# A change to a kernel

A Trainium2 kernel in Tile. Each change is traced through the code before it is run; then its result is given, and at the end why.

## The inputs

From the reference program:

~~~python
kernel_name = 'mk_adj_resnorm_d4_adj_512_a36b6e'
~~~

The reference program's inputs, by name, type and shape:

~~~text
x: float32 [2708, 512]
adj: float32 [2708, 2708]
L1_gnn_W_sa: float32 [512, 512]
L1_gnn_a_sa: float32 [1, 1024]
L1_gnn_W_gcnb: float32 [512, 512]
L1_gnn_b_gcnb: float32 [512]
L1_gnn_Wa: float32 [1, 1024]
L1_gnn_ba: float32 [1]
L1_gnn_Wb: float32 [1, 1024]
L1_gnn_bb: float32 [1]
L2_gnn_weight: float32 [4, 512, 512]
L3_gnn_W: float32 [512, 512]
L3_gnn_b: float32 [512]
~~~

## The kernel

This version passes the check below.

~~~python
from contextlib import ExitStack
import concourse.bass as bass
import concourse.tile as tile
from concourse import mybir
from concourse._compat import with_exitstack
from concourse.masks import make_identity
F32 = mybir.dt.float32
BF = mybir.dt.bfloat16
AF = mybir.ActivationFunctionType
ALU = mybir.AluOpType
P = 128
EPS = 1e-5
NH = 1354
KT = 11
RANGES = [(0, 384), (384, 384), (768, 256), (1024, 330)]
RANGES0 = [(768, 256), (0, 384), (384, 384), (1024, 330)]
PLAIN = dict(P1=0, P7=1, P5=2, P6=3, P2=4, P4=5, P3=6)
FIRST = [("11", "B11", "a"), ("12", "B21", "a"), ("11", "B12", "b"), ("12", "B22", "b"),
         ("21", "B11", "c"), ("22", "B21", "c"), ("21", "B12", "d"), ("22", "B22", "d")]
STAT = dict(P1="B11", P7="T3", P5="T1", P6="T2", P2="B21", P4="T4", P3="B22")
MOV = dict(P1="11", P7="s3", P5="21", P6="11", P2="12", P4="22", P3="12")
RING = 44
NTMP = 12
def wt(k):
    return min(P, NH - k * P) if k < KT else P
@with_exitstack
def gnn_kernel(ctx: ExitStack, tc: tile.TileContext, x, adjT, w_sa, a_sa, w_gcn, b_gcn, wab, bab, w_hop, w_out,
               b_out, out):
    nc = tc.nc
    N, D = x.shape
    NT = 2 * KT
    DC = D // P
    HD = D // 2
    assert N == 2 * NH and D == 512
    const = ctx.enter_context(tc.tile_pool(name="const", bufs=1))
    feat = ctx.enter_context(tc.tile_pool(name="feat", bufs=1))
    pool = ctx.enter_context(tc.tile_pool(name="pool", bufs=1))
    small = ctx.enter_context(tc.tile_pool(name="small", bufs=6))
    psum = ctx.enter_context(tc.tile_pool(name="psum", bufs=1, space=bass.MemoryType.PSUM))
    dram = ctx.enter_context(tc.tile_pool(name="dram", bufs=1, space=bass.MemoryType.DRAM))
    ident = const.tile([P, P], F32, name="ident")
    make_identity(nc, ident)
    ones_bf = const.tile([P, P], BF, name="ones_bf")
    nc.vector.memset(ones_bf, 1.0)
    ones_f = const.tile([P, 1], F32, name="ones_f")
    nc.vector.memset(ones_f, 1.0)
    neg_half = const.tile([P, 1], F32, name="neg_half")
    nc.vector.memset(neg_half, -0.5)
    neg_s = const.tile([P, NT], F32, name="neg_s")
    neg_s01 = const.tile([P, NT], F32, name="neg_s01")
    g_col = const.tile([P, NT], F32, name="g_col")
    nc.vector.memset(g_col, 0.0)
    gate_x = const.tile([P, NT, 2], F32, name="gate_x")
    gate = const.tile([P, NT, 2], F32, name="gate")
    rcol = const.tile([P, NT, 2], F32, name="rcol")
    rdeg = const.tile([P, NT], F32, name="rdeg")
    wab_sb = const.tile([P, 2 * DC, 2], F32, name="wab_sb")
    bab_sb = const.tile([P, 2], F32, name="bab_sb")
    vmat = const.tile([P, DC, 4], F32, name="vmat")
    def feature(nm):
        return [dram.tile([wt(t % KT), D], F32, name=f"{nm}{t}", tag=f"{nm}{t}") for t in range(NT)]
    X1, XB, X2, Y0, Y1, Y2, X3 = (feature(nm) for nm in ("X1_", "XB_", "X2_", "Y0_", "Y1_", "Y2_", "X3_"))
    X0 = [x[h * NH + k * P : h * NH + k * P + wt(k), :] for h in range(2) for k in range(KT)]
    OUT = [out[h * NH + k * P : h * NH + k * P + wt(k), :] for h in range(2) for k in range(KT)]
    X2T, X3T, SROW, DROW = ({(R0, h): dram.tile([c, w], F32, name=f"{nm}{R0}_{h}", tag=f"{nm}{R0}_{h}")
                             for R0, w in RANGES for h in range(2)}
                            for nm, c in (("X2T", D), ("X3T", D), ("SR", 2), ("DR", 1)))
    def bcast(src, n):
        return bass.AP(tensor=src.tensor, offset=src.offset, ap=[[0, P], [1, n]])
    def ring_tile(nm):
        return pool.tile([P, 384], F32, name=nm, tag="ring", bufs=RING)
    def tmp(nm):
        return pool.tile([P, 384], F32, name=nm, tag="tmp", bufs=NTMP)
    def trans(nm):
        return pool.tile([P, 384], F32, name=nm, tag="ring", bufs=RING)
    def nat(nm):
        return pool.tile([P, D], F32, name=nm, tag="nat", bufs=7)
    def mask_tile():
        return pool.tile([P, 384], BF, name="mask", tag="mask", bufs=3)
    def bank(nm, shape=None):
        return psum.tile(shape or [P, D], F32, name=nm, tag="x", bufs=8)
    events = []
    def at(pos, fn):
        events.append((pos, len(events), fn))
    X = {}
    def feat_tile(s, k):
        if k < KT:
            return feat.tile([P, HD], F32, name=f"{s}_{k}", tag=f"{s}_{k}")
        return feat.tile([P, HD], F32, name=f"{s}_{k}", tag=f"e{k}_0")
    EXT = {"T3": (1, 0), "T1": (1, 1), "T2": (2, 0), "B21": (2, 1), "T4": (3, 0), "B22": (3, 1)}
    ext = {}
    def ext_tile(s, k):
        if s == "B11":
            return feat.tile([P, HD], F32, name=f"eB{k}", tag=f"eB{k}")
        i, half = EXT[s]
        if (k, i) not in ext:
            ext[k, i] = feat.tile([P, D], F32, name=f"e{k}_{i}", tag=f"e{k}_{i}")
        return ext[k, i][:, half * HD : (half + 1) * HD]
    def load_w(src, k):
        ts = []
        for c in range(DC):
            t = feat.tile([P, D], F32, name=f"w{k}_{c}", tag=f"e{k}_{c}")
            nc.scalar.dma_start(out=t, in_=src[c * P : (c + 1) * P, :])
            ts.append(t)
        return ts
    def new_x(s, k):
        X[s, k] = feat_tile(s, k) if k < KT else ext_tile(s, k)
        return X[s, k]
    b12 = {}
    def x_sums(k):
        w = wt(k)
        b = b12.pop(k)
        b11, b21, b22 = (X[s, k] for s in ("B11", "B21", "B22"))
        for d, i, j in (("T1", b, b11), ("T2", b22, "T1"), ("T4", b21, "T2"), ("T3", b22, b)):
            j = X[j, k] if isinstance(j, str) else j
            o = b if d == "T3" and ("B12", k) in X else new_x(d, k)
            nc.vector.tensor_tensor(o[:w], i[:w], j[:w], ALU.subtract)
        X.pop(("B12", k), None)
    def b12_tile(k):
        b12[k] = pool.tile([P, HD], F32, name="b12", tag="b12", bufs=3)
        return b12[k]
    def x_source(src, k):
        if k < KT:
            lo, hi = src[k], src[KT + k]
        else:
            e = (k - KT) * P
            lo, hi = src[0][e : e + P, :], src[0][HD + e : HD + e + P, :]
        return lo[:, :HD], lo[:, HD:], hi[:, :HD], hi[:, HD:]
    def x_load(src, k, s, eng):
        w = wt(k)
        q = x_source(src, k)[("B11", "B12", "B21", "B22").index(s)]
        t = b12_tile(k) if s == "B12" else new_x(s, k)
        eng.dma_start(out=t[:w], in_=q)
    def next_x(base, src, direct, sums=0.95, halves=0.50):
        for k in range(KT):
            late = (k * P) >= RANGES[-1][0]
            q = nc.gpsimd
            f = k / KT
            if not late:
                at(base - 5.8 + f, lambda k=k: x_load(src, k, "B11", q))
                at(base - 1.8 + f, lambda k=k: x_load(src, k, "B21", q))
                at(base - 0.8 + f, lambda k=k: x_load(src, k, "B22", q))
                at(base - 0.8 + f, lambda k=k: x_load(src, k, "B12", q))
                at(base - 0.4 + f, lambda k=k: x_sums(k))
            else:
                at(base + halves + 0.05 * (k - 8), lambda k=k: x_load(src, k, "B21", q))
                at(base + halves + 0.01 + 0.05 * (k - 8), lambda k=k: x_load(src, k, "B22", q))
                if not direct:
                    at(base + 0.3 + 0.1 * (k - 8), lambda k=k: x_load(src, k, "B11", q))
                    at(base + 0.31 + 0.1 * (k - 8), lambda k=k: x_load(src, k, "B12", q))
                at(base + sums + 0.03 * (k - 8), lambda k=k: x_sums(k))
    def next_ext(base, src):
        for k in (KT, KT + 1):
            def go(k=k):
                ext.clear() if k == KT else None
                for s in ("B11",):
                    x_load([src], k, s, nc.scalar)
            at(base + 0.2, go)
            def rest(k=k):
                for s in ("B22", "B12", "B21"):
                    x_load([src], k, s, nc.scalar)
                x_sums(k)
            at(base + 1.05 + 0.2 * (k - KT), rest)
    def sweep(base, nk, ranges, prep=None, extra=None, done=None, evac=None, ext_src=None, lead=0.0, first=False,
              late=None, sums=False):
        A, spare = {}, {}
        for r, (R0, n) in enumerate(ranges):
            plain = first and r == 0
            pb = base + 7 * r - plain
            ph = PLAIN
            ks = range(nk)
            def load(ij, k, R0=R0, n=n, r=r, plain=plain):
                hi, hj = int(ij[0]) - 1, int(ij[1]) - 1
                w = wt(k)
                if plain and ij == "22" and k >= KT - 8:
                    i = k - (KT - 8)
                    if i % 2 == 0:
                        spare[i // 2] = feat.tile([P, D], F32, name="aw", tag=f"e{KT + 1}_{i // 2}")
                    t = spare[i // 2][:, i % 2 * HD : i % 2 * HD + n]
                else:
                    t = ring_tile("a" + ij)
                if k < KT:
                    j0 = hj * NH + k * P
                    src = adjT[j0 : j0 + w, hi * NH + R0 : hi * NH + R0 + n]
                else:
                    e = hj * HD + (k - KT) * P
                    src = ext_src[R0, hi][e : e + P, :]
                nc.sync.dma_start(out=t[:w, :n], in_=src)
                A[r, ij, k] = t
            def prepare(ij, k, r=r, R0=R0, n=n):
                prep(r, R0, n, int(ij[0]) - 1, int(ij[1]) - 1, k, A[r, ij, k])
            def comb(dst, a, b, op, k, n=n, r=r, R0=R0):
                w = wt(k)
                if dst == "s3":
                    A[r, "s3", k] = ring_tile("s3")
                nc.vector.tensor_tensor(A[r, dst, k][:w, :n], A[r, a, k][:w, :n], A[r, b, k][:w, :n], op)
                if sums and (dst, a) in (("21", "21"), ("12", "12")):
                    add_run(R0, int(dst == "21"), n, w, A[r, dst, k])
            when = {"11": (-1.0, 1.0), "21": (-0.4, 1.0), "22": (0.5, 1.0), "12": (2.4, 1.0)}
            cw = {"s3": 0.3, "s1": 1.1, "s2": 2.1, "s4": 5.05}
            pw = {ij: (p + 0.3, f) for ij, (p, f) in when.items()}
            if plain:
                when = {"11": (-4.0, 0.2), "12": (-3.8, 0.2), "21": (-2.4, 0.4), "22": (-1.6, 0.4)}
                pw = {"11": (-0.9, 0.6), "12": (-0.3, 0.6), "21": (1.5, 1.5), "22": (3.0, 1.5)}
            for ij in ("11", "21", "22", "12"):
                for k in ks:
                    p, f = when[ij]
                    at(pb + p - lead + f * k / nk, lambda ij=ij, k=k, load=load: load(ij, k))
                    if prep is not None and k < KT:
                        p, f = pw[ij]
                        at(pb + p + f * k / nk, lambda ij=ij, k=k, prepare=prepare: prepare(ij, k))
            for k in ks if not plain else ():
                f = 0.75 * k / nk
                at(pb + cw["s3"] + f, lambda k=k, comb=comb: comb("s3", "11", "21", ALU.subtract, k))
                at(pb + cw["s1"] + f, lambda k=k, comb=comb: comb("21", "21", "22", ALU.add, k))
                at(pb + cw["s2"] + f, lambda k=k, comb=comb: comb("11", "21", "11", ALU.subtract, k))
                at(pb + cw["s4"] + f, lambda k=k, comb=comb: comb("12", "12", "11", ALU.subtract, k))
            B = {}
            def step(p, k, k0, k1, B=B, n=n, r=r):
                home, start = {"P1": ("u", 1), "P6": ("u", 0), "P7": ("c", 1), "P4": ("c", 0), "P5": ("d", 1),
                               "P3": ("d", 0), "P2": ("a", 1)}[p]
                w = wt(k)
                for c in range(2):
                    if k == k0 and start:
                        B[home, c] = bank("acc" + home)
                    nc.tensor.matmul(B[home, c][:, :n], X[STAT[p], k][:w, c * P : (c + 1) * P],
                                     A[r, MOV[p], k][:w, :n], start=bool(start and k == k0), stop=k == k1,
                                     skip_group_check=True)
            def plain_step(i, k, B=B, n=n, r=r):
                ij, st, home = FIRST[i]
                w = wt(k)
                for c in range(2):
                    if k == 0 and i % 2 == 0:
                        B[home, c] = bank("acc" + home)
                    nc.tensor.matmul(B[home, c][:, :n], X[st, k][:w, c * P : (c + 1) * P], A[r, ij, k][:w, :n],
                                     start=i % 2 == 0 and k == 0, stop=i % 2 == 1 and k == nk - 1)
            if plain:
                for i in range(8):
                    for k in ks:
                        at(pb + i + k / nk, lambda i=i, k=k, step=plain_step: step(i, k))
            for p, i in ph.items() if not plain else ():
                order = list(ks)
                pos = {k: i + k / nk for k in ks}
                if p == "P1" and r == 0 and late is not None:
                    order = [k for k in ks if not 8 <= k < KT] + [8, 9, 10]
                    pos.update({k: i + j / nk for j, k in enumerate(order)})
                    pos.update({k: i + late + 0.05 * (k - 8) for k in (8, 9, 10)})
                for k in ks:
                    at(pb + pos[k], lambda p=p, k=k, step=step, o=order: step(p, k, o[0], o[-1]))
            T = {}
            C = {}
            def copy_out(nm, home, T=T, B=B, n=n):
                for c in range(2):
                    T[nm, c] = tmp(nm)
                    nc.scalar.copy(T[nm, c][:, :n], B[home, c][:, :n])
            def add(nm, t, other, h, e, T=T, B=B, C=C, n=n):
                for c in range(2):
                    o = B[other, c] if len(other) == 1 else T[other, c]
                    d = T[t, c] if nm == t else tmp(nm)
                    nc.vector.tensor_tensor(d[:, :n], T[t, c][:, :n], o[:, :n], ALU.add)
                    T[nm, c] = d
                    if h is not None:
                        C[h, 2 * e + c] = d
            e = 1.02
            if plain:
                def whole(home, h, e, C=C, B=B, n=n):
                    for c in range(2):
                        C[h, 2 * e + c] = tmp("C")
                        nc.scalar.copy(C[h, 2 * e + c][:, :n], B[home, c][:, :n])
                for i, (home, h, e) in enumerate((("a", 0, 0), ("b", 0, 1), ("c", 1, 0), ("d", 1, 1))):
                    at(pb + 2 * i + 2.02, lambda a=(home, h, e), f=whole: f(*a))
            else:
                at(pb + ph["P1"] + e + (late or 0 if r == 0 else 0), lambda f=copy_out: f("P1c", "u"))
                at(pb + ph["P7"] + e, lambda f=copy_out: f("W", "c"))
                at(pb + ph["P5"] + e, lambda f=add: f("W", "W", "d", None, None))
                at(pb + ph["P6"] + e, lambda f=copy_out: f("U2", "u"))
                at(pb + ph["P6"] + e + 0.02, lambda f=add: f("W", "W", "U2", 1, 1))
                at(pb + ph["P2"] + e, lambda f=add: f("P1c", "P1c", "a", 0, 0))
                at(pb + ph["P4"] + e, lambda f=add: f("C21", "U2", "c", 1, 0))
                at(pb + ph["P3"] + e, lambda f=add: f("U2", "U2", "d", 0, 1))
            if extra is not None:
                extra(pb, r, R0, n, A)
            for h in (1, 0):
                ts = list(range(R0 // P, (R0 + n + P - 1) // P))
                last = r == len(ranges) - 1
                p0 = pb + (6.08 if h else 7.06) if not plain else pb + (8.08 if h else 4.08)
                done(p0, 0.12 if last and not h else 0.3, last, R0, n, h, C,
                     [(h * KT + k, k * P - R0, wt(k)) for k in ts])
    def layernorm(dsts, y, w, on_scalar=False):
        st = small.tile([P, 6], F32, name="st")
        nc.vector.bn_stats(st[:w], y[:w])
        mv = small.tile([P, 2], F32, name="mv")
        nc.vector.bn_aggr(mv[:w], st[:w])
        rstd = small.tile([P, 2], F32, name="rstd")
        nc.vector.tensor_scalar(rstd[:w, 0:1], mv[:w, 1:2], EPS, None, ALU.add)
        nc.gpsimd.tensor_tensor(rstd[:w, 1:2], rstd[:w, 0:1], neg_half[:w], ALU.pow)
        if on_scalar:
            nc.vector.scalar_tensor_tensor(rstd[:w, 0:1], mv[:w, 0:1], -1.0, rstd[:w, 1:2], ALU.mult, ALU.mult)
        for d, c0, c1 in dsts:
            if on_scalar:
                nc.scalar.activation(d[:w], y[:w, c0:c1], AF.Identity, bias=rstd[:w, 0:1], scale=rstd[:w, 1:2])
                continue
            nc.vector.tensor_scalar(d[:w], y[:w, c0:c1], mv[:w, 0:1], rstd[:w, 1:2], ALU.subtract, ALU.mult)
    def targets(t, direct, nm):
        if direct:
            k = t % KT
            return [(new_x("B11", k), 0, HD), (b12_tile(k), HD, D)]
        o = nat(nm)
        return [(o, 0, D)]
    def store(dst, dsts, w):
        for d, c0, c1 in dsts:
            nc.gpsimd.dma_start(out=dst[:, c0:c1], in_=d[:w])
    def cols(dsts, c):
        for d, c0, c1 in dsts:
            if c0 <= c * P < c1:
                return d[:, c * P - c0 : (c + 1) * P - c0]
    def untranspose(C, h, lo, w):
        ps = bank("ps_n")
        for c in range(DC):
            nc.tensor.transpose(ps[:w, c * P : (c + 1) * P], C[h, c][:, lo : lo + w], ident)
        return ps
    def transposed(dsts, w):
        ps = bank("ps_t", [P, DC, P])
        for c in range(DC):
            nc.tensor.transpose(ps[:, c, :w], cols(dsts, c)[:w], ident[:w, :w])
        t = pool.tile([P, DC, P], F32, name="xT", tag="xT", bufs=2)
        nc.scalar.copy(t[:, :, :w], ps[:, :, :w])
        return t
    def dense(lhs, wts, w):
        ps = bank("ps_d")
        for c in range(DC):
            nc.tensor.matmul(ps[:w], lhs(c), wts[c], start=c == 0, stop=c == DC - 1)
        return ps
    def fetch(src, nm="ld"):
        t = nat(nm)
        nc.sync.dma_start(out=t[: src.shape[0]], in_=src)
        return t
    def store_T(dst, xT, lo, w):
        nc.gpsimd.dma_start(out=dst[:, lo : lo + w].rearrange("(c p) i -> p c i", p=P), in_=xT[:, :, :w])
    S = [28.0 * s for s in range(8)]
    row, run, rd = {}, {}, {}
    cnt = {}
    def tiles_of(R0, n):
        return list(range(R0 // P, (R0 + n + P - 1) // P))
    def count_tile(R0, n, h, i, t=None, on_vector=False):
        w = wt(i % KT)
        if t is None:
            t = trans("cl")
            j0 = (i // KT) * NH + (i % KT) * P
            nc.sync.dma_start(out=t[:w, :n], in_=adjT[j0 : j0 + w, h * NH + R0 : h * NH + R0 + n])
        m = mask_tile()
        if on_vector:
            nc.vector.tensor_scalar(m[:w, :n], t[:w, :n], 0.0, None, ALU.is_gt)
        else:
            nc.scalar.activation(m[:w, :n], t[:w, :n], AF.Sign)
            nc.scalar.activation(m[:w, :n], m[:w, :n], AF.Relu)
        if i == 0:
            cnt[h] = bank("cnt", [P, 4])
        for j, q in enumerate(tiles_of(R0, n)):
            wq = wt(q)
            nc.tensor.matmul(cnt[h][:wq, j : j + 1], m[:w, q * P - R0 : q * P - R0 + wq], ones_bf[:w, 0:1],
                             start=i == 0 and j == 0, stop=i == NT - 1, skip_group_check=True)
    def count_row(R0, n, h):
        ts = tiles_of(R0, n)
        r = small.tile([P, 2, 4], F32, name="r", bufs=2)
        ps = cnt.pop(h)
        pr = bank("pr")
        if wt(ts[-1]) < P:
            nc.vector.memset(r[:, 0, :], 1.0)
        for j, q in enumerate(ts):
            nc.vector.tensor_scalar(r[: wt(q), 0, j : j + 1], ps[: wt(q), j : j + 1], 1.0, None, ALU.max)
        m = len(ts)
        nc.gpsimd.tensor_tensor(r[:, 1, :m], r[:, 0, :m], neg_half.to_broadcast([P, m]), ALU.pow)
        for j, q in enumerate(ts):
            w = wt(q)
            nc.tensor.transpose(pr[:, q * P - R0 : q * P - R0 + w], r[:w, 1, j : j + 1].to_broadcast([w, P]),
                                ident[:w, :w])
        row[R0, h] = ring_tile("row")
        nc.scalar.copy(row[R0, h][:, :n], pr[:, :n])
    def add_run(R0, h, n, w, t):
        if (R0, h) not in run:
            run[R0, h] = ring_tile("run")
            nc.vector.tensor_copy(run[R0, h][:, :n], t[:, :n])
        else:
            nc.vector.tensor_tensor(run[R0, h][:w, :n], run[R0, h][:w, :n], t[:w, :n], ALU.add)
    def prep0(r, R0, n, h, hj, k, a):
        w = wt(k)
        t = trans("s")
        nc.vector.scalar_tensor_tensor(t[:w, :n], a[:w, :n], 0.0, row[R0, h][:w, :n], ALU.is_gt, ALU.mult)
        nc.vector.tensor_tensor(a[:w, :n], a[:w, :n], t[:w, :n], ALU.add)
        if r == 0:
            add_run(R0, h, n, w, a)
    def run_sums(R0, n, h, after, quarters=True):
        ps = bank("rs", [P, 4])
        t = run[R0, h] if h and quarters else run.pop((R0, h))
        if quarters and h == 0:
            o = run.pop((R0, 1))
            nc.vector.tensor_tensor(t[:, :n], t[:, :n], o[:, :n], ALU.add)
        ts = list(range(R0 // P, (R0 + n + P - 1) // P))
        for i, k in enumerate(ts):
            nc.tensor.matmul(ps[: wt(k), i : i + 1], t[:, k * P - R0 : k * P - R0 + wt(k)], ones_f, start=True,
                             stop=True)
        r = small.tile([P, 4], F32, name="rd", bufs=4)
        for i, k in enumerate(ts):
            after(r[: wt(k), i : i + 1], ps[: wt(k), i : i + 1], h * KT + k, wt(k))
            rd[h * KT + k] = r[:, i : i + 1]
    def extra0(pb, r, R0, n, A):
        if r == 0:
            for h in range(2):
                for i in range(NT):
                    q = f"{h + 1}{i // KT + 1}"
                    at(pb + (-3.7 + 0.05 * i if h == 0 else 0.2 + 0.05 * i),
                       lambda h=h, i=i, q=q: count_tile(R0, n, h, i, A[0, q, i % KT], h == 0))
                at(pb + (-2.0 if h == 0 else 1.4), lambda h=h: count_row(R0, n, h))
        if r + 1 < len(RANGES0):
            R1, n1 = RANGES0[r + 1]
            for h, p in ((0, 1.0), (1, 3.8)):
                for i in range(NT):
                    at(pb + p + 2.5 * i / NT, lambda i=i, h=h: count_tile(R1, n1, h, i))
                at(pb + p + 2.55, lambda h=h: count_row(R1, n1, h))
        def inverse(o, s, t, w):
            nc.vector.reciprocal(o, s)
        at(pb + (6.0 if r else 2.5), lambda: run_sums(R0, n, 0, inverse, r > 0))
        at(pb + (2.6 if r else 4.9), lambda: run_sums(R0, n, 1, inverse, r > 0))
    def done0(p0, dp, last, R0, n, h, C, tiles):
        for i, (t, lo, w) in enumerate(tiles):
            got = {}
            def a(t=t, got=got):
                got["x"] = fetch(X0[t])
            def b(t=t, lo=lo, w=w, got=got):
                ps = untranspose(C, h, lo, w)
                y = got["x"]
                nc.vector.scalar_tensor_tensor(y[:w], ps[:w], rd[t][:w], y[:w], ALU.mult, ALU.add)
                o = targets(t, last and not h, "o")
                layernorm(o, y, w, not last)
                store(X1[t], o, w)
                got["o"] = o
            def c(w=w, got=got):
                got["xT"] = transposed(got["o"], w)
            def d(t=t, lo=lo, w=w, got=got):
                ps = bank("pg", [P, 4])
                for c in range(DC):
                    nc.tensor.matmul(ps[:w], got["xT"][:, c, :w], vmat[:, c, :], start=c == 0, stop=c == DC - 1)
                q = slice(t, t + 1)
                nc.vector.tensor_scalar(neg_s[:w, q], ps[:w, 1:2], -1.0, None, ALU.mult)
                nc.vector.tensor_scalar(neg_s01[:w, q], ps[:w, 1:2], -0.01, None, ALU.mult)
                nc.vector.tensor_tensor(gate_x[:w, t, :], ps[:w, 2:4], bab_sb[:w], ALU.add)
                s = small.tile([P, 2], F32, name="s")
                nc.vector.tensor_copy(s[:w, 0:1], ps[:w, 0:1])
                nc.vector.tensor_scalar(s[:w, 1:2], ps[:w, 0:1], 0.01, None, ALU.mult)
                nc.vector.tensor_tensor(g_col[:w, q], s[:w, 0:1], s[:w, 1:2], ALU.max)
                nc.vector.tensor_tensor(rcol[:w, t, :], g_col[:w, q].to_broadcast([w, 2]), s[:w], ALU.subtract)
                for m in range(2):
                    nc.gpsimd.dma_start(out=SROW[R0, h][m : m + 1, lo : lo + w].rearrange("a i -> i a"),
                                        in_=rcol[:w, t, m : m + 1])
            p = p0 + dp * i
            at(p - 0.3, a)
            at(p, b)
            at(p + 0.5, c)
            at(p + 0.65, d)
    def start0():
        ws = load_w(w_sa, KT)
        nc.scalar.dma_start(out=wab_sb, in_=wab)
        nc.scalar.dma_start(out=bab_sb, in_=bcast(bab, 2))
        y = nat("vy")
        for n in range(2):
            v = nat("va")
            nc.scalar.dma_start(out=v, in_=bcast(a_sa[:, n * D : (n + 1) * D], D))
            for c in range(DC):
                nc.vector.scalar_tensor_tensor(y, ws[c], 1.0, v, ALU.mult, ALU.mult,
                                               accum_out=vmat[:, c, n : n + 1])
        for c in range(DC):
            nc.vector.tensor_copy(vmat[:, c, 2:4], wab_sb[:, DC + c, :])
    def x0_load(k, s):
        if s == "B12":
            X["B12", k] = b12[k] = X["T3", k] = feat_tile("T3", k)
            nc.sync.dma_start(out=b12[k][: wt(k)], in_=x_source(X0, k)[1])
        else:
            x_load(X0, k, s, nc.scalar if s == "B11" else nc.sync)
    for k in range(KT):
        f = k / KT
        at(-5.0 + f, lambda k=k: x0_load(k, "B11"))
        at(-4.5 + 0.3 * f, lambda k=k: x0_load(k, "B21"))
        at(-4.0 + 0.3 * f, lambda k=k: x0_load(k, "B12"))
        at(-3.0 + 0.3 * f, lambda k=k: x0_load(k, "B22"))
        at(6.0 + 0.9 * f, lambda k=k: x_sums(k))
    at(2.6, start0)
    sweep(S[0], KT, RANGES0, prep=prep0, extra=extra0, done=done0, first=True, lead=0.3, sums=True)
    next_x(S[1], X1, True)
    W = {}
    vec = {}
    def start1():
        W[1] = load_w(w_gcn, KT)
        vec[1] = const.tile([P, D], F32, name="vec", tag="vec")
        nc.scalar.dma_start(out=vec[1], in_=bcast(b_gcn, D))
    at(S[1] - 1.0, start1)
    deg = {}
    def extra1(pb, r, R0, n, A):
        ts = list(range(R0 // P, (R0 + n + P - 1) // P))
        def go(ij, k):
            h = int(ij[0]) - 1
            w = wt(k)
            m = mask_tile()
            nc.vector.tensor_scalar(m[:w, :n], A[r, ij, k][:w, :n], 0.0, None, ALU.not_equal)
            first = ij == "11" and k == 0
            if first:
                deg[r] = bank("deg", [P, 8])
            for i, q in enumerate(ts):
                wq = wt(q)
                nc.tensor.matmul(deg[r][:wq, 4 * h + i : 4 * h + i + 1], m[:w, q * P - R0 : q * P - R0 + wq],
                                 ones_bf[:w, 0:1], start=first and i == 0, stop=True, skip_group_check=True)
        for ij, p in (("11", -0.6), ("21", 0.05), ("22", 0.9), ("12", 4.1)):
            for k in range(KT):
                at(pb + p + 0.8 * k / KT, lambda ij=ij, k=k: go(ij, k))
        def end():
            for h in range(2):
                for i, q in enumerate(ts):
                    wq = wt(q)
                    o = rdeg[:wq, h * KT + q : h * KT + q + 1]
                    nc.vector.tensor_scalar(o, deg[r][:wq, 4 * h + i : 4 * h + i + 1], 1.0, None, ALU.max)
                    nc.vector.reciprocal(o, o)
                    nc.gpsimd.dma_start(out=DROW[R0, h][0:1, q * P - R0 : q * P - R0 + wq].rearrange("a i -> i a"),
                                        in_=o)
        at(pb + 5.0, end)
    def done1(p0, dp, last, R0, n, h, C, tiles):
        for i, (t, lo, w) in enumerate(tiles):
            def b(t=t, lo=lo, w=w):
                pz = bank("pz", [P, 2])
                for c in range(DC):
                    nc.tensor.matmul(pz[:w], C[h, c][:, lo : lo + w], wab_sb[:, c, :], start=c == 0,
                                     stop=c == DC - 1)
                nc.vector.tensor_tensor(gate[:w, t, :], pz[:w], gate_x[:w, t, :], ALU.add)
                nc.scalar.activation(gate[:w, t, :], gate[:w, t, :], AF.Sigmoid)
                px = dense(lambda c: C[h, c][:, lo : lo + w], W[1], w)
                y = nat("y")
                nc.vector.tensor_tensor(y[:w], px[:w], vec[1][:w], ALU.add)
                nc.scalar.mul(y[:w], y[:w], gate[:w, t, 1:2])
                nc.gpsimd.dma_start(out=XB[t], in_=y[:w])
            at(p0 + dp * i, b)
    sweep(S[1], KT, RANGES, extra=extra1, done=done1, late=0.85)
    eps_col = const.tile([P, NT], F32, name="eps_col")
    def start2():
        W[2] = load_w(w_sa, KT + 1)
        nc.scalar.activation(eps_col, g_col, AF.Exp)
        nc.vector.tensor_scalar(eps_col, eps_col, 1e-5, None, ALU.mult)
    at(S[2] - 1.9, start2)
    def start2b():
        W[3] = load_w(w_hop[3], KT)
    at(S[2] + 2.5, start2b)
    def prep2(r, R0, n, h, hj, k, a):
        w = wt(k)
        t = hj * KT + k
        e, f = trans("e"), trans("f")
        nc.scalar.activation(e[:w, :n], row[R0, h][0][:w, :n], AF.Exp, bias=neg_s[:w, t : t + 1])
        nc.scalar.activation(f[:w, :n], row[R0, h][1][:w, :n], AF.Exp, bias=neg_s01[:w, t : t + 1])
        nc.vector.tensor_tensor(e[:w, :n], e[:w, :n], f[:w, :n], ALU.min)
        nc.vector.scalar_tensor_tensor(a[:w, :n], a[:w, :n], 0.0, e[:w, :n], ALU.not_equal, ALU.mult)
    def extra2(pb, r, R0, n, A):
        def rows(h):
            row[R0, h] = [ring_tile("row") for _ in range(2)]
            for m in range(2):
                nc.sync.dma_start(out=row[R0, h][m][:, :n], in_=bcast(SROW[R0, h][m : m + 1, :], n))
        def share(o, s, t, w):
            nc.vector.tensor_tensor(o, s, eps_col[:w, t : t + 1], ALU.add)
            nc.vector.reciprocal(o, o)
            nc.vector.tensor_tensor(o, o, gate[:w, t, 0:1], ALU.mult)
        at(pb - 1.6, lambda: rows(0))
        at(pb - 1.0, lambda: rows(1))
        at(pb + 6.0, lambda: run_sums(R0, n, 0, share))
        at(pb + 2.6, lambda: run_sums(R0, n, 1, share))
    def done2(p0, dp, last, R0, n, h, C, tiles):
        gots = []
        for i, (t, lo, w) in enumerate(tiles):
            got = {}
            gots.append(got)
            def a(t=t, got=got):
                got["xb"] = fetch(XB[t])
            def b(t=t, lo=lo, w=w, got=got):
                px = dense(lambda c: C[h, c][:, lo : lo + w], W[2], w)
                y = got["xb"]
                nc.vector.scalar_tensor_tensor(y[:w], px[:w], rd[t][:w], y[:w], ALU.mult, ALU.add)
            def c(t=t, w=w, got=got):
                nc.scalar.activation(got["xb"][:w], got["xb"][:w], AF.Sigmoid)
            def d(t=t, w=w, got=got):
                got["x1"] = fetch(X1[t])
                y = got["x1"]
                nc.vector.tensor_tensor(y[:w], y[:w], got["xb"][:w], ALU.add)
                layernorm([(y, 0, D)], y, w)
                nc.gpsimd.dma_start(out=X2[t], in_=y[:w])
            def e(lo=lo, w=w, got=got):
                xT = transposed([(got["x1"], 0, D)], w)
                store_T(X2T[R0, h], xT, lo, w)
                got["xT"] = xT
            def f(t=t, w=w, got=got):
                ps = dense(lambda c: got["xT"][:, c, :w], W[3], w)
                o = targets(t, last and not h, "y0")
                for tl, c0, c1 in o:
                    nc.scalar.copy(tl[:w], ps[:w, c0:c1])
                store(Y0[t], o, w)
            m = len(tiles)
            g = min(dp, 0.28)
            p = p0 + g * i
            q = p0 + g * m + 0.02 + 0.04 * i
            at(p - 0.3, a)
            at(p, b)
            at(q, c)
            at(q + 0.1, d)
            at(q + 0.32 + 0.6 * dp * i, e)
            at(q + 0.5 + 0.6 * dp * i, f)
    sweep(S[2], KT, RANGES, prep=prep2, extra=extra2, done=done2, lead=0.3, sums=True)
    def hop_done(dst):
        def done(p0, dp, last, R0, n, h, C, tiles):
            for i, (t, lo, w) in enumerate(tiles):
                def b(t=t, lo=lo, w=w):
                    ps = untranspose(C, h, lo, w)
                    o = targets(t, last and not h, "y")
                    for tl, c0, c1 in o:
                        nc.scalar.copy(tl[:w], ps[:w, c0:c1])
                    store(dst[t], o, w)
                at(p0 + dp * i, b)
        return done
    def done5(p0, dp, last, R0, n, h, C, tiles):
        for i, (t, lo, w) in enumerate(tiles):
            got = {}
            def a(t=t, got=got):
                got["x"] = fetch(X2[t])
            def b(t=t, lo=lo, w=w, got=got):
                ps = untranspose(C, h, lo, w)
                y = got["x"]
                nc.vector.tensor_tensor(y[:w], ps[:w], y[:w], ALU.add)
                o = targets(t, last and not h, "o")
                layernorm(o, y, w)
                store(X3[t], o, w)
                got["o"] = o
            def c(lo=lo, w=w, got=got):
                store_T(X3T[R0, h], transposed(got["o"], w), lo, w)
            p = p0 + dp * i
            at(p - 0.3, a)
            at(p, b)
            at(p + 0.5, c)
    for s, hop, src, done in ((3, 2, Y0, hop_done(Y1)), (4, 1, Y1, hop_done(Y2)), (5, 0, Y2, done5)):
        next_x(S[s], src, True, *((1.3, 0.95) if s == 3 else (0.95, 0.5)))
        next_ext(S[s], w_hop[hop])
        sweep(S[s], KT + 2, RANGES, done=done, ext_src=X2T, late=1.4 if s == 3 else 0.85)
    next_x(S[6], X3, True)
    def start6():
        W[6] = load_w(w_out, KT)
        vec[6] = const.tile([P, D], F32, name="vec", tag="vec")
        nc.scalar.dma_start(out=vec[6], in_=bcast(b_out, D))
    at(S[6] + 2.0, start6)
    def extra6(pb, r, R0, n, A):
        def rows(h):
            row[R0, h] = ring_tile("row")
            nc.sync.dma_start(out=row[R0, h][:, :n], in_=bcast(DROW[R0, h], n))
        for h in range(2):
            at(pb + 3.0, lambda h=h: rows(h))
    def done6(p0, dp, last, R0, n, h, C, tiles):
        def pre(c):
            t = trans("x3T")
            nc.sync.dma_start(out=t[:, :n], in_=X3T[R0, h][c * P : (c + 1) * P, :])
            y = C[h, c]
            nc.vector.tensor_tensor(y[:, :n], y[:, :n], t[:, :n], ALU.add)
            nc.vector.tensor_tensor(y[:, :n], y[:, :n], row[R0, h][:, :n], ALU.mult)
            nc.vector.tensor_tensor(y[:, :n], y[:, :n], t[:, :n], ALU.add)
        order = (2, 3, 0, 1) if h else (0, 1, 2, 3)
        early = {(1, 2): -2.0, (1, 3): -1.9, (0, 0): -2.0, (0, 1): -1.9}
        for j, c in enumerate(order):
            at(p0 + early.get((h, c), 0.01 * j), lambda c=c: pre(c))
        for i, (t, lo, w) in enumerate(tiles):
            got = {}
            def a(t=t, got=got):
                got["x"] = fetch(X3[t])
            def b(t=t, lo=lo, w=w, got=got):
                px = dense(lambda c: C[h, c][:, lo : lo + w], W[6], w)
                y = nat("y")
                nc.vector.tensor_tensor(y[:w], px[:w], vec[6][:w], ALU.add)
                nc.vector.scalar_tensor_tensor(y[:w], y[:w], 0.0, got["x"][:w], ALU.max, ALU.add)
                layernorm([(y, 0, D)], y, w)
                nc.sync.dma_start(out=OUT[t], in_=y[:w])
            p = p0 + 0.2 + dp * i
            at(p - 0.3, a)
            at(p, b)
    sweep(S[6], KT, RANGES, extra=extra6, done=done6, late=0.85)
    for _, _, fn in sorted(events, key=lambda e: e[:2]):
        fn()
def kernel(x, adj, L1_gnn_W_sa, L1_gnn_a_sa, L1_gnn_W_gcnb, L1_gnn_b_gcnb, L1_gnn_Wa, L1_gnn_ba, L1_gnn_Wb,
           L1_gnn_bb, L2_gnn_weight, L3_gnn_W, L3_gnn_b):
    import numpy as np
    import concourse.bacc as bacc
    from concourse.bass_utils import run_bass_kernel_spmd
    def arr(v):
        return np.asarray(v)
    host = {
        "x": arr(x),
        "adjT": arr(adj).T,
        "w_sa": arr(L1_gnn_W_sa),
        "a_sa": arr(L1_gnn_a_sa),
        "w_gcn": arr(L1_gnn_W_gcnb),
        "b_gcn": arr(L1_gnn_b_gcnb).reshape(1, -1),
        "wab": np.stack([arr(L1_gnn_Wa).reshape(-1, P), arr(L1_gnn_Wb).reshape(-1, P)]).transpose(2, 1, 0),
        "bab": np.concatenate([arr(L1_gnn_ba), arr(L1_gnn_bb)]).reshape(1, 2),
        "w_hop": arr(L2_gnn_weight),
        "w_out": arr(L3_gnn_W),
        "b_out": arr(L3_gnn_b).reshape(1, -1),
    }
    nc = bacc.Bacc("TRN2", target_bir_lowering=False, num_devices=1)
    arrays, args = {}, []
    for name, a in host.items():
        a = np.ascontiguousarray(a)
        arrays[f"in_{name}"] = a
        args.append(nc.dram_tensor(f"in_{name}", a.shape, mybir.dt.from_np(a.dtype), kind="ExternalInput").ap())
    args.append(nc.dram_tensor("out_0", host["x"].shape, F32, kind="ExternalOutput").ap())
    with tile.TileContext(nc) as tc:
        gnn_kernel(tc, *args)
    r = run_bass_kernel_spmd(nc, [arrays], core_ids=[0])
    return r.results[0]["out_0"]
~~~

## The check

Each version is built for the chip and then run in the instruction-level simulator with its race detector on. The run must end, and the outputs must be finite and agree with the reference within bounds. A version can fail by a data race, a semaphore race, a deadlock, NaN or inf, wrong values, a read of memory that it has not written, or a refusal by the build. The simulator fills memory that was never written with NaN and refuses most reads of bytes that still belong to an earlier tile. Tile gives a tile its slot at its first write; tiles of one tag take their slots in the order in which the code first writes them, while other ready work may be reordered; a deadlock over slots is found when the kernel is built. The race detector takes semaphore waits and drains, with what follows from them, as order. Queue order serves between TensorE's matmuls and transposes, except in the row-tile case below; on another engine it does not order a compute instruction's write after an earlier compute instruction's read, whatever the distance. It also counts as data races, when nothing orders them, two engines on one PSUM bank and 32-partition quadrant, reads included; two matmuls from different row tiles of one tiling mode into one bank and quadrant; and two Pool instructions in which different Q7 cores both read or both write the same 16 partitions, the cores being counted from each operand's start partition. A wait on an engine's compute instruction covers its earlier compute instructions. Most reads of SBUF or PSUM bytes last written under another tensor's name are refused, padding included.

## Change 1, to the kernel above

~~~diff
--- before.py
+++ after.py
@@ -14,11 +14,11 @@
 KT = 11
 RANGES = [(0, 384), (384, 384), (768, 256), (1024, 330)]
 RANGES0 = [(768, 256), (0, 384), (384, 384), (1024, 330)]
-PLAIN = dict(P1=0, P7=1, P5=2, P6=3, P2=4, P4=5, P3=6)
+PLAIN = dict(P1=0, P7=1, P5=2, P6=3, P4=4, P2=5, P3=6)
 FIRST = [("11", "B11", "a"), ("12", "B21", "a"), ("11", "B12", "b"), ("12", "B22", "b"),
          ("21", "B11", "c"), ("22", "B21", "c"), ("21", "B12", "d"), ("22", "B22", "d")]
 STAT = dict(P1="B11", P7="T3", P5="T1", P6="T2", P2="B21", P4="T4", P3="B22")
-MOV = dict(P1="11", P7="s3", P5="21", P6="11", P2="12", P4="22", P3="12")
+MOV = dict(P1="11", P7="s3", P5="21", P6="11", P2="12", P4="22", P3="11")
 RING = 44
 NTMP = 12
 def wt(k):
@@ -138,7 +138,7 @@
             f = k / KT
             if not late:
                 at(base - 5.8 + f, lambda k=k: x_load(src, k, "B11", q))
-                at(base - 1.8 + f, lambda k=k: x_load(src, k, "B21", q))
+                at(base - 0.9 + f, lambda k=k: x_load(src, k, "B21", q))
                 at(base - 0.8 + f, lambda k=k: x_load(src, k, "B22", q))
                 at(base - 0.8 + f, lambda k=k: x_load(src, k, "B12", q))
                 at(base - 0.4 + f, lambda k=k: x_sums(k))
@@ -194,10 +194,10 @@
                 if dst == "s3":
                     A[r, "s3", k] = ring_tile("s3")
                 nc.vector.tensor_tensor(A[r, dst, k][:w, :n], A[r, a, k][:w, :n], A[r, b, k][:w, :n], op)
-                if sums and (dst, a) in (("21", "21"), ("12", "12")):
+                if sums and (dst, a) in (("21", "21"), ("11", "12")):
                     add_run(R0, int(dst == "21"), n, w, A[r, dst, k])
-            when = {"11": (-1.0, 1.0), "21": (-0.4, 1.0), "22": (0.5, 1.0), "12": (2.4, 1.0)}
-            cw = {"s3": 0.3, "s1": 1.1, "s2": 2.1, "s4": 5.05}
+            when = {"11": (-1.0, 1.0), "21": (-0.4, 1.0), "22": (0.5, 1.0), "12": (3.2, 1.0)}
+            cw = {"s3": 0.3, "s1": 1.1, "s2": 2.1, "s4": 4.3}
             pw = {ij: (p + 0.3, f) for ij, (p, f) in when.items()}
             if plain:
                 when = {"11": (-4.0, 0.2), "12": (-3.8, 0.2), "21": (-2.4, 0.4), "22": (-1.6, 0.4)}
@@ -214,7 +214,7 @@
                 at(pb + cw["s3"] + f, lambda k=k, comb=comb: comb("s3", "11", "21", ALU.subtract, k))
                 at(pb + cw["s1"] + f, lambda k=k, comb=comb: comb("21", "21", "22", ALU.add, k))
                 at(pb + cw["s2"] + f, lambda k=k, comb=comb: comb("11", "21", "11", ALU.subtract, k))
-                at(pb + cw["s4"] + f, lambda k=k, comb=comb: comb("12", "12", "11", ALU.subtract, k))
+                at(pb + cw["s4"] + f, lambda k=k, comb=comb: comb("11", "12", "11", ALU.subtract, k))
             B = {}
             def step(p, k, k0, k1, B=B, n=n, r=r):
                 home, start = {"P1": ("u", 1), "P6": ("u", 0), "P7": ("c", 1), "P4": ("c", 0), "P5": ("d", 1),
@@ -420,7 +420,7 @@
                 at(pb + p + 2.55, lambda h=h: count_row(R1, n1, h))
         def inverse(o, s, t, w):
             nc.vector.reciprocal(o, s)
-        at(pb + (6.0 if r else 2.5), lambda: run_sums(R0, n, 0, inverse, r > 0))
+        at(pb + (5.6 if r else 2.5), lambda: run_sums(R0, n, 0, inverse, r > 0))
         at(pb + (2.6 if r else 4.9), lambda: run_sums(R0, n, 1, inverse, r > 0))
     def done0(p0, dp, last, R0, n, h, C, tiles):
         for i, (t, lo, w) in enumerate(tiles):
@@ -485,7 +485,7 @@
         at(-3.0 + 0.3 * f, lambda k=k: x0_load(k, "B22"))
         at(6.0 + 0.9 * f, lambda k=k: x_sums(k))
     at(2.6, start0)
-    sweep(S[0], KT, RANGES0, prep=prep0, extra=extra0, done=done0, first=True, lead=0.3, sums=True)
+    sweep(S[0], KT, RANGES0, prep=prep0, extra=extra0, done=done0, first=True, sums=True)
     next_x(S[1], X1, True)
     W = {}
     vec = {}
@@ -509,7 +509,7 @@
                 wq = wt(q)
                 nc.tensor.matmul(deg[r][:wq, 4 * h + i : 4 * h + i + 1], m[:w, q * P - R0 : q * P - R0 + wq],
                                  ones_bf[:w, 0:1], start=first and i == 0, stop=True, skip_group_check=True)
-        for ij, p in (("11", -0.6), ("21", 0.05), ("22", 0.9), ("12", 4.1)):
+        for ij, p in (("11", -0.6), ("21", 0.05), ("22", 0.9), ("12", 3.6)):
             for k in range(KT):
                 at(pb + p + 0.8 * k / KT, lambda ij=ij, k=k: go(ij, k))
         def end():
@@ -566,7 +566,7 @@
             nc.vector.tensor_tensor(o, o, gate[:w, t, 0:1], ALU.mult)
         at(pb - 1.6, lambda: rows(0))
         at(pb - 1.0, lambda: rows(1))
-        at(pb + 6.0, lambda: run_sums(R0, n, 0, share))
+        at(pb + 5.6, lambda: run_sums(R0, n, 0, share))
         at(pb + 2.6, lambda: run_sums(R0, n, 1, share))
     def done2(p0, dp, last, R0, n, h, C, tiles):
         gots = []
@@ -607,7 +607,7 @@
             at(q + 0.1, d)
             at(q + 0.32 + 0.6 * dp * i, e)
             at(q + 0.5 + 0.6 * dp * i, f)
-    sweep(S[2], KT, RANGES, prep=prep2, extra=extra2, done=done2, lead=0.3, sums=True)
+    sweep(S[2], KT, RANGES, prep=prep2, extra=extra2, done=done2, sums=True)
     def hop_done(dst):
         def done(p0, dp, last, R0, n, h, C, tiles):
             for i, (t, lo, w) in enumerate(tiles):
@@ -663,7 +663,7 @@
             nc.vector.tensor_tensor(y[:, :n], y[:, :n], row[R0, h][:, :n], ALU.mult)
             nc.vector.tensor_tensor(y[:, :n], y[:, :n], t[:, :n], ALU.add)
         order = (2, 3, 0, 1) if h else (0, 1, 2, 3)
-        early = {(1, 2): -2.0, (1, 3): -1.9, (0, 0): -2.0, (0, 1): -1.9}
+        early = {(1, 2): -2.0, (1, 3): -1.9, (0, 0): -1.0, (0, 1): -0.95}
         for j, c in enumerate(order):
             at(p0 + early.get((h, c), 0.01 * j), lambda c=c: pre(c))
         for i, (t, lo, w) in enumerate(tiles):
@@ -683,6 +683,13 @@
     sweep(S[6], KT, RANGES, extra=extra6, done=done6, late=0.85)
     for _, _, fn in sorted(events, key=lambda e: e[:2]):
         fn()
+    last = {}
+    for i in nc.cur_bb.bb.instructions:
+        if i.engine in last:
+            tc.add_manual_dep(i, last[i.engine].name,
+                              mybir.DependencyInfo(mybir.DependencyClass.NoSync, mybir.DependencyReason.DATA),
+                              reason="order of the list")
+        last[i.engine] = i
 def kernel(x, adj, L1_gnn_W_sa, L1_gnn_a_sa, L1_gnn_W_gcnb, L1_gnn_b_gcnb, L1_gnn_Wa, L1_gnn_ba, L1_gnn_Wb,
            L1_gnn_bb, L2_gnn_weight, L3_gnn_W, L3_gnn_b):
     import numpy as np
~~~

### Trace

1. The hunks, in the diff's order.
   - `PLAIN` swaps P4 (now 4) and P2 (now 5). It touches the PSUM homes "c" and "a" and the times of their `add` events.
   - `MOV["P3"]` becomes "11", a ring tile.
   - `next_x`: B21 loads go from base-1.8 to base-0.9 on the Pool queue.
   - `comb`: the `sums` key becomes ("11", "12"). "12" loads move to 3.2, and s4 moves to 4.3.
   - s4 now writes "11" in place of "12".
   - `run_sums(.., 0, ..)` moves to 5.6 in `extra0` and `extra2`.
   - `lead=0.3` goes from sweeps 0 and 2.
   - The `extra1` mask for "12" moves from 4.1 to 3.6.
   - `done6`: `early` for (0,0) and (0,1) becomes -1.0 and -0.95.
   - A new closing loop calls `tc.add_manual_dep(i, last[i.engine].name, ...)`, chaining each engine's instructions in list order.

2. P4/P2 swap. P4 accumulates into "c" (P7 started it at 1) and ends below 5. The `add("C21","U2","c",1,0)` falls at 4+1.02 = 5.02, and U2 was copied at 4.02. P2 opens "a" at 5, and `add("P1c","P1c","a",0,0)` falls at 6.02. Done h=1 starts at 6.08 and needs C21 and W (4.04). Done h=0 starts at 7.06 and needs P1c and U2 (7.02). All values exist before they are read.

3. s4 into "11". Does it destroy a value still needed? P6 reads "11" at 3+k/nk and s4 at k=0 is at 4.3. For k=10 of 11, P6 is at 3.91 and s4 at 4.98. P3 reads "11" at 6+k/nk, so it sees 12-s2, the same value as before. P2 reads "12" unmodified at 5+k/nk, as it should. The Tile dependencies cover the in-place write.

4. Is "12" ready for s4? Loads are at 3.2+k/nk, prep at 3.5+k/nk and s4 at 4.3+0.75k/nk. With nk=11 and k=10 these are 4.11, 4.41 and 4.98. With nk=13 and k=12 the load is at 4.12 and s4 at 4.99. The raw "12" mask in `extra1` at k=10 is 3.6+0.73 = 4.33, after its load at 4.11. In order.

5. Row sums. s4 calls `comb("11","12","11",...)`, which matches the new key, while s2 is ("11","21") and does not. `add_run` uses key 0 and ends at 4.98, before `run_sums` at 5.6. That sum is 12+11-(21+22), and adding run[R0,1] gives 11+12. The arithmetic holds.

6. `done6` early. (0,0) is at 7.06-1.0 = 6.06 and (0,1) at 6.11, both after C[0,0] and C[0,1] are set at 6.02. No missing key.

7. The closing loop. Before it, only data dependencies and the tag order constrained the schedule, so "other ready work" could pass a blocked instruction. With the chain, an instruction waiting for a slot holds back everything later in the list on its engine. The question becomes whether any first write needs a slot whose release lies later in the list, behind something that the blocked engine must first do.

8. Ring tag, 44 slots, nk=13. By 0.9615 the list holds 13 "11", 13 "21", 12 s3 and 6 "22", which is 44; "22" k=6 is the 45th. A release comes from P7 k=0 at 1.0 on TensorE, which needs only s3 k=0 and P1. s3 k=12 (VectorE, 0.992) then waits for P7 k=1 at 1.077. Between those points TensorE needs nothing from later VectorE work. For example, the `done2` dense at 1.052 uses xT, copied on ScalarE. This one drains.

9. b12 tag, `bufs=3`, in `next_x(S[1], X1, True)`, base 28. Pool issues the B12 load for k at base-0.8+k/11, and `x_sums(k)` on VectorE is its last reader, at base-0.4+k/11. For this sweep `("B12", k)` is no longer in X, so b12 is freed once `x_sums(k)` has finished. Relative to base:
   - B12 loads: k=0 -0.800, k=1 -0.709, k=2 -0.618, k=3 -0.527, k=4 -0.436.
   - x_sums: k=0 -0.400, k=1 -0.309.
   Four or five tiles are wanted where there are three slots. k=3 must wait for x_sums 0, and k=4 for x_sums 1.

10. Can those releases run under the chain? For k=3: x_sums 0 needs B21, B22, B12 and B11 of k=0, all earlier on Pool (B21 is now at -0.9). The last Pool-dependent VectorE work before it is the `done0` layernorm at -0.62, whose pow is on Pool before -0.527. So x_sums 0 runs and k=3 gets its slot.

11. For k=4, the last range of sweep 0 has pb=21, so `done0` for h=1 has p0 = 27.08, or base-0.92, with dp 0.3. Its tiles are 8, 9 and 10, so `b` falls at -0.92, -0.62 and -0.32. The third lies between B12 k=4 (-0.436) and x_sums 1 (-0.309).
    That `b` calls `layernorm`, which issues `nc.gpsimd.tensor_tensor(rstd[:w, 1:2], ..., ALU.pow)` and then `nc.vector.tensor_scalar(d[:w], ..., rstd[:w, 1:2], ...)`.

12. The cycle follows.
    - On Pool, the pow at -0.32 is chained behind the B12 k=4 DMA.
    - That DMA needs a b12 slot, freed by x_sums 1.
    - On VectorE, x_sums 1 at -0.309 is chained behind the layernorm's `tensor_scalar` at -0.32.
    - That `tensor_scalar` reads the pow's result.
    All k here are below 8, so none takes the `late` branch. In the earlier version x_sums 1 or the pow could be scheduled ahead, and nothing closed this cycle.

13. Could the edge point the other way? Then each engine would have to run its list backwards against its data dependencies, which is a cycle as well. Either reading ends in a wait that cannot be met. How the builder walks `nc.cur_bb.bb.instructions` is not printed; on its face the list holds the traced instructions with their engines, Pool DMAs included.

14. Forecast: the data flow of the s4, P3 and P2 edits holds, and so do the row sums. The chain together with three b12 slots closes a slot cycle between Pool and VectorE before sweep 1, on every schedule, so the build should find a deadlock over slots.

Verdict before the run: it deadlocks (chance of passing: 11 in 100).

### Result

The version deadlocked.

~~~text
DeadlockException: Deadlock detected!
Tile b12_4571 (needed by I-4572, InstDMACopy from kernel.py::133) is waiting for a slot of tag 'b12' (without tag= or offset=, a tile's tag is its name) of pool 'pool' (bufs=3); all of that tag's slots are held by b12_4507, b12_4535, b12_4551.
If the tiles on a line above must be live at the same time, raise bufs= for their tag or give some of them another tag.
  line 720, in kernel: with tile.TileContext(nc) as tc:
~~~

## Trying a fix

Steps 9 to 12 found it: `b12_4571` is B12 k=4; `b12_4507`, `b12_4535`, `b12_4551` are k=1 to 3. Loads must trail `x_sums` by under three tiles. In sweep 3, `rest` for k=12 (1.25) repeats the cycle: k=8 to 10 hold `b12` until 1.3.

~~~diff
--- before.py
+++ after.py
@@ -141,5 +141,5 @@
                 at(base - 0.9 + f, lambda k=k: x_load(src, k, "B21", q))
                 at(base - 0.8 + f, lambda k=k: x_load(src, k, "B22", q))
-                at(base - 0.8 + f, lambda k=k: x_load(src, k, "B12", q))
+                at(base - 0.6 + f, lambda k=k: x_load(src, k, "B12", q))
                 at(base - 0.4 + f, lambda k=k: x_sums(k))
             else:
@@ -161,5 +161,5 @@
                     x_load([src], k, s, nc.scalar)
                 x_sums(k)
-            at(base + 1.05 + 0.2 * (k - KT), rest)
+            at(base + 1.05 + 0.3 * (k - KT), rest)
     def sweep(base, nk, ranges, prep=None, extra=None, done=None, evac=None, ext_src=None, lead=0.0, first=False,
               late=None, sums=False):
~~~

B12 k now stands at -0.6+k/11, after `x_sums` k-3 at -0.673+k/11, so three slots serve in list order; the direct tiles at 0.06, 0.18 and 0.30 fit too. `rest` for k=12 moves to 1.35, after `x_sums` 8 and 9 and before P7 needs it. No memory is added. The chain stays, so the main risk is a hidden wait on another tag: the ring passes 44 in sweeps 2 to 5, though P7 appears to drain it. Chance of passing: 64 in 100.

The patched version passed the check.

The run confirms that the chained order now builds and passes in the simulator; nothing ran on a chip. The patch cures the fault for the check and keeps the chain, giving up half of B12's lead. "Loads must trail" reverses the order: `x_sums` follows the load, and k=3's wait drained in step 10, so a lead of under three tiles is enough but not necessary. The 0.3 spacing was not tested alone.

## Why change 1 failed

A slot wait under the chain is harmless unless the freeing read, or something before it on its engine, needs the blocked write or later work of the blocked engine, directly or through other engines. The rule comes from the code's `tc.add_manual_dep` loop and the slot count of the tag. The passing kernel had the same B12 load and `x_sums` times and as many slots, but no chain, so the `ALU.pow` could go ahead of the blocked load.

On a chip. The build stops while the instructions are being ordered, so no program exists and nothing reaches a chip.

The trace in hindsight. The forecast was right. Steps 9 to 12 decided it, and their times recount. The trace stopped at the first cycle and did not reach `next_ext` in sweep 3, where the printed times show a second one, between ScalarE and VectorE: the B12 load for k=12 waits for `x_sums` 8 (1.30), which stands on VectorE behind `x_sums` 12 (1.25), a reader of that load. Step 8 says that P7 k=0 needs only s3 k=0 and P1; it also reads `X["T3", 0]`, which `x_sums` 0 writes. That write stands earlier in the list, so the ring still drains. Step 13 left the direction of the edge open; the deadlock on `b12`, and the pass with the chain kept, fit list order. The patched version also bears out step 8 as far as the check goes: 44 ring slots sufficed under the chain.

To carry over. When a change pins every engine to the order of the list, check for each tag whose slots are reused that the reader freeing a slot comes before the write that needs it. Otherwise, check that neither that reader nor anything before it on its engine waits, directly or through other engines, on the blocked write or on later work of the blocked engine.
